# A change to a kernel

A Trainium2 kernel in Tile. Each change is traced through the code before it is run; then its result is given, and at the end why.

## The inputs

From the reference program:

~~~python
kernel_name = 'mk_adj_preln_d4_adj_256_105b7a'
~~~

The reference program's inputs, by name, type and shape:

~~~text
x: float32 [16, 1024, 256]
adj: int32 [1024, 1024]
L0_gnn_W: float32 [256, 256]
L0_gnn_a: float32 [512, 1]
L1_gnn_W: float32 [256, 256]
L1_gnn_a: float32 [512, 1]
L2_gnn_w_qkv: float32 [256, 768]
L2_gnn_ln1_g: float32 [256]
L2_gnn_ln1_b: float32 [256]
L2_gnn_ln2_g: float32 [256]
L2_gnn_ln2_b: float32 [256]
L2_gnn_w1: float32 [256, 256]
L2_gnn_b1: float32 [256]
L2_gnn_w2: float32 [256, 256]
L2_gnn_b2: float32 [256]
L3_gnn_W: float32 [4, 256, 64]
L3_gnn_a: float32 [4, 128]
~~~

## The kernel

This version passes the check below. Parts that the changes do not touch are left out, as marked.

~~~python
import heapq
import itertools
from collections import defaultdict
from contextlib import ExitStack
import concourse.bass as bass
import concourse.tile as tile
from concourse import mybir
from concourse.masks import make_identity
from concourse._compat import with_exitstack
F32 = mybir.dt.float32
BF16 = mybir.dt.bfloat16
U8 = mybir.dt.uint8
I32 = mybir.dt.int32
AF = mybir.ActivationFunctionType
ALU = mybir.AluOpType
AX = mybir.AxisListType
PSUM = bass.MemoryType.PSUM
P = 128
MASKED = -(2.0**100)
START = 3.0e38
EPS = 1e-5
H2 = 8
GAT_HIGH, GAT_LOW = 2.0**45, 2.0**-45
INV_HIGH, INV_LOW = 2.0**80, 2.0**-90
def rows(w):
    return w.rearrange("(k p) f -> p k f", p=P)
def flat(a):
    return a.rearrange("f o -> (f o)")
def one_row(v):
    return v.rearrange("(o f) -> o f", o=1)
def general_path(tc, x, adj, l0_w, l0_a, l1_w, l1_a, w_qkv, ln1_g, ln1_b, ln2_g, ln2_b, w1, b1, w2, b2, l3_w, l3_a, out):
    nc = tc.nc
    B, N, C = x.shape
    NT, KC, HALF = N // P, C // P, 512
    NH, TH = N // HALF, HALF // P
# ... lines 36 to 38 left out
    with ExitStack() as ctx:
        const = ctx.enter_context(tc.tile_pool(name="g_const", bufs=1))
        state = ctx.enter_context(tc.tile_pool(name="g_state", bufs=1))
        work = ctx.enter_context(tc.tile_pool(name="g_work", bufs=2))
        small = ctx.enter_context(tc.tile_pool(name="g_small", bufs=2))
        ps_sc = ctx.enter_context(tc.tile_pool(name="g_ps_sc", bufs=2, space=PSUM))
        ps_tp = ctx.enter_context(tc.tile_pool(name="g_ps_tp", bufs=2, space=PSUM))
        ps_mm = ctx.enter_context(tc.tile_pool(name="g_ps_mm", bufs=2, space=PSUM))
        ident = const.tile([P, P], F32, name="g_ident")
        make_identity(nc, ident)
        minus_half = const.tile([P, NT], F32, name="g_minus_half")
        nc.vector.memset(minus_half, -0.5)
        def spread(v, name):
            t = const.tile([P, v.shape[0]], F32, name=name)
            nc.scalar.dma_start(out=t, in_=one_row(v).to_broadcast([P, v.shape[0]]))
            return t
        def gat_weights(w_heads, a1s, a2s, name):
            heads = len(w_heads)
            hs = C // heads
            wx = const.tile([P, KC, C + heads], F32, name=f"{name}_wx")
            wd = const.tile([P, KC, heads], F32, name=f"{name}_wd")
            for h in range(heads):
                nc.scalar.dma_start(out=wx[:, :, h * hs : (h + 1) * hs], in_=rows(w_heads[h]))
            for h in range(heads):
                for a, to in ((a1s[h], wx[:, :, C + h]), (a2s[h], wd[:, :, h])):
                    ab = work.tile([P, hs], F32, tag="ab", name="g_ab")
                    nc.scalar.dma_start(out=ab, in_=one_row(a).to_broadcast([P, hs]))
                    for k in range(KC):
                        scr = work.tile([P, hs], F32, tag="ab", name="g_scr")
# ... lines 68 to 78 left out
        mask_nz = const.tile([P, NT, N], BF16, name="g_mask_nz")
        mask_pos = const.tile([P, NT, N], BF16, name="g_mask_pos")
        for t in range(NT):
            at = work.tile([P, N], I32, tag="u", name="g_at")
# ... lines 83 to 85 left out
        qkv_sb = const.tile([P, KC, 3 * C], F32, name="g_qkv")
        nc.scalar.dma_start(out=qkv_sb, in_=rows(w_qkv))
        w1_sb = const.tile([P, KC, C], F32, name="g_w1")
        nc.scalar.dma_start(out=w1_sb, in_=rows(w1))
        w2_sb = const.tile([P, KC, C], F32, name="g_w2")
        nc.scalar.dma_start(out=w2_sb, in_=rows(w2))
        b1_sb = const.tile([P, KC, 1], F32, name="g_b1")
        nc.scalar.dma_start(out=b1_sb, in_=b1.rearrange("(k p o) -> p k o", p=P, o=1))
        g1_sb, be1_sb = spread(ln1_g, "g_g1"), spread(ln1_b, "g_be1")
        g2_sb, be2_sb = spread(ln2_g, "g_g2"), spread(ln2_b, "g_be2")
        b2_sb = spread(b2, "g_b2")
        def norm_stats(src):
            stats = small.tile([P, NT, 2], F32, tag="stats", name="g_stats")
            for t in range(NT):
                st = small.tile([P, 6], F32, tag="bn", name="g_st")
                nc.vector.bn_stats(st, src[:, t, :])
                nc.vector.bn_aggr(stats[:, t, :], st)
            r = small.tile([P, NT], F32, tag="rstd", name="g_rstd")
            nc.gpsimd.tensor_scalar(r, stats[:, :, 1], EPS, None, ALU.add)
            nc.gpsimd.tensor_tensor(r, r, minus_half, ALU.pow)
            return stats, r
        def transpose_rows(src, dst, t, func):
            tp = ps_tp.tile([P, KC, P], F32, tag="tp", name="g_tp")
            for k in range(KC):
                nc.tensor.transpose(tp[:, k, :], src[:, k * P : (k + 1) * P], ident)
            nc.scalar.activation(dst[:, :, t * P : (t + 1) * P], tp, func)
        def project(dst, lhsT, rhs):
            for k in range(KC):
                nc.tensor.matmul(dst, lhsT=lhsT[:, k, :], rhs=rhs[:, k, :], start=(k == 0), stop=(k == KC - 1))
        def layer_of(xb, layer):
# ... lines 116 to 123 left out
            hT = state.tile([P, KC, N], F32, tag="hT", name="g_hT")
            y = state.tile([P, NT, C], F32, tag="y", name="g_y")
            for t in range(NT):
                xn = work.tile([P, C], F32, tag="xn", name="g_xn")
# ... lines 128 to 131 left out
            if layer == 2:
                qT = state.tile([P, KC, N], F32, tag="qT", name="g_qT")
                kT = state.tile([P, KC, N], F32, tag="kT", name="g_kT")
                for m in range(2 * KC):
                    for n in range(NH):
                        cols = slice(n * HALF, (n + 1) * HALF)
                        pm = ps_mm.tile([P, HALF], F32, tag="mm", name="g_pm")
                        project(pm, qkv_sb[:, :, m * P : (m + 1) * P], hT[:, :, cols])
                        nc.scalar.copy((qT, kT)[m // KC][:, m % KC, cols], pm)
            v = state.tile([P, NT, C + H3], F32, tag="v", name="g_v")
            for t in range(NT):
                pm = ps_mm.tile([P, HALF], F32, tag="mm", name="g_pm")
                project(pm[:, :width], hT[:, :, t * P : (t + 1) * P], wx)
                nc.scalar.copy(v[:, t, :width], pm[:, :width])
            for h in range(heads):
                if layer != 2:
                    dps = ps_sc.tile([P, N], F32, tag="sc", name="g_dps")
# ... lines 149 to 155 left out
                    dst = work.tile([P, N], F32, tag="dst", name="g_dst")
                    nc.scalar.copy(dst, dps)
                for t in range(NT):
                    u = work.tile([P, N], F32, tag="u", name="g_u")
                    top = small.tile([P, 1], F32, tag="top", name="g_top")
                    neg = small.tile([P, 2], F32, tag="neg", name="g_neg")
                    total = small.tile([P, 1], F32, tag="total", name="g_total")
                    if layer == 2:
                        r0, k = (h * D2) % P, (h * D2) // P
                        sc = ps_sc.tile([P, N], F32, tag="sc", name="g_sc")
# ... lines 166 to 175 left out
                    else:
# ... lines 177 to 180 left out
                        t1 = work.tile([P, N], F32, tag="t1", name="g_t1")
# ... lines 182 to 186 left out
                    pT = work.tile([P, NT, P], F32, tag="pT", name="g_pT")
                    for n in range(NH):
                        tp = ps_tp.tile([P, TH, P], F32, tag="tp", name="g_tpp")
# ... lines 190 to 193 left out
                    av = ps_mm.tile([P, HALF], F32, tag="mm", name="g_av")
                    for j in range(NT):
                        nc.tensor.matmul(av[:, :hs], lhsT=pT[:, j, :], rhs=v[:, j, cols], start=(j == 0), stop=(j == NT - 1))
                    inv = small.tile([P, 1], F32, tag="inv", name="g_inv")
# ... lines 198 to 208 left out
            else:
                for t in range(NT):
                    e = work.tile([P, C], F32, tag="xn", name="g_e")
# ... lines 212 to 215 left out
        def feed_forward(xb, y):
            stats, r = norm_stats(y)
            xT = state.tile([P, KC, N], F32, tag="qT", name="g_xT")
            uT = state.tile([P, KC, N], F32, tag="kT", name="g_uT")
# ... lines 220 to 225 left out
            for m in range(KC):
                for n in range(NH):
                    cols = slice(n * HALF, (n + 1) * HALF)
                    pm = ps_mm.tile([P, HALF], F32, tag="mm", name="g_pm")
                    project(pm, w1_sb[:, :, m * P : (m + 1) * P], xT[:, :, cols])
                    nc.scalar.activation(uT[:, m, cols], pm, AF.Relu, bias=b1_sb[:, m, :])
            for t in range(NT):
                pm = ps_mm.tile([P, HALF], F32, tag="mm", name="g_pm")
# ... lines 234 to 241 left out
        with tc.For_i(0, B, 1) as b:
            xb = state.tile([P, NT, C], F32, tag="x", name="g_x")
            nc.sync.dma_start(out=xb, in_=x[bass.ds(b, 1)].rearrange("o (t p) c -> p (o t) c", p=P))
            for layer in range(4):
                layer_of(xb, layer)
            nc.sync.dma_start(out=out[bass.ds(b, 1)].rearrange("o (t p) c -> p (o t) c", p=P), in_=xb)
def fast_path(tc, bad, x, adj, l0_w, l0_a, l1_w, l1_a, w_qkv, ln1_g, ln1_b, ln2_g, ln2_b, w1, b1, w2, b2, l3_w, l3_a, out):
    nc = tc.nc
    B, N, C = x.shape
    assert B % 2 == 0 and B > 2
    NT, KC, HALF = N // P, C // P, 512
    NH, TH = N // HALF, HALF // P
    D2 = C // H2
    SCALE2 = 1.0 / float(D2) ** 0.5
    H3, _, HS3 = l3_w.shape
    ALPHA = {0: 0.01, 1: 0.2, 3: 0.2}
    HEADS = {0: 1, 1: 1, 2: H2, 3: H3}
    QUAD = P // D2
    ctx = ExitStack()
    with ctx:
        const = ctx.enter_context(tc.tile_pool(name="const", bufs=1))
        state = ctx.enter_context(tc.tile_pool(name="state", bufs=2))
        work = ctx.enter_context(tc.tile_pool(name="work", bufs=2))
        small = ctx.enter_context(tc.tile_pool(name="small", bufs=2))
        ps_sc = ctx.enter_context(tc.tile_pool(name="ps_sc", bufs=2, space=PSUM))
        ps_acc = ctx.enter_context(tc.tile_pool(name="ps_acc", bufs=2, space=PSUM))
        ps_mm = ctx.enter_context(tc.tile_pool(name="ps_mm", bufs=2, space=PSUM))
        ctx.enter_context(tc.manual_schedule())
        xs = {}
        def load_x(b):
            xs[b] = state.tile([P, NT, C], F32, tag="x", name=f"x{b}", bufs=3)
            for n in range(NH):
                ts = slice(n * TH, (n + 1) * TH)
                nc.sync.dma_start(out=xs[b][:, ts, :], in_=x[b, n * HALF : (n + 1) * HALF, :].rearrange("(t p) c -> p t c", p=P))
        load_x(0)
        ident = const.tile([P, P], F32, name="ident")
        make_identity(nc, ident)
        ident_b = const.tile([P, P], BF16, name="ident_b")
        nc.vector.tensor_copy(ident_b, ident)
        minus_half = const.tile([P, 1], F32, name="minus_half")
        nc.vector.memset(minus_half, -0.5)
        def spread(v, name):
            t = const.tile([P, v.shape[0]], F32, name=name)
            nc.sync.dma_start(out=t, in_=one_row(v).to_broadcast([P, v.shape[0]]))
            return t
        def gat_weights(eng, w_heads, a, alpha, name):
            heads = len(w_heads)
            hs = C // heads
            wx = const.tile([P, KC, C + 3 * heads], F32, name=f"{name}_wx")
            for h in range(heads):
                eng.dma_start(out=wx[:, :, h * hs : (h + 1) * hs], in_=rows(w_heads[h]))
            ab = work.tile([P, 2 * C], F32, tag="p", name="ab", bufs=9)
            eng.dma_start(out=ab, in_=one_row(a).to_broadcast([P, 2 * C]))
            def fill(h):
                for half, uses in ((0, ((0, alpha - 1.0),)), (1, ((1, 1.0 - alpha), (2, alpha)))):
                    for part, factor in uses:
                        for k in range(KC):
                            col = C + part * heads + h
                            scr = work.tile([P, HALF], F32, tag="elu", name="scr", bufs=1)
                            nc.vector.scalar_tensor_tensor(
                                scr[:, :hs], wx[:, k, h * hs : (h + 1) * hs], factor,
                                ab[:, (2 * h + half) * hs : (2 * h + half + 1) * hs], ALU.mult, ALU.mult,
                                accum_out=wx[:, k, col : col + 1],
                            )
            return wx, [lambda h=h: fill(h) for h in range(heads)]
        wx0, fill0 = gat_weights(nc.scalar, [l0_w], flat(l0_a), ALPHA[0], "l0")
        edges = [state.tile([P, 2, N], I32, tag="big", name="edges", bufs=4) for _ in range(NT // 2)]
        for t in range(NT):
            nc.sync.dma_start(out=edges[t // 2][:, t % 2, :], in_=adj[t * P : (t + 1) * P, :])
        load_x(1)
        wx1, fill1 = gat_weights(nc.sync, [l1_w], flat(l1_a), ALPHA[1], "l1")
        wx3, fill3 = gat_weights(
            nc.sync, [l3_w[h] for h in range(H3)], l3_a.rearrange("h a -> (h a)"), ALPHA[3], "l3"
        )
        qkv_sb = const.tile([P, KC, 3 * C], F32, name="qkv_sb")
        nc.sync.dma_start(out=qkv_sb, in_=rows(w_qkv))
        load_x(2)
        w1_sb = const.tile([P, KC, C], F32, name="w1_sb")
        nc.sync.dma_start(out=w1_sb, in_=rows(w1))
        w2_sb = const.tile([P, KC, C], F32, name="w2_sb")
        nc.sync.dma_start(out=w2_sb, in_=rows(w2))
        b1_sb = const.tile([P, KC, 1], F32, name="b1_sb")
        nc.sync.dma_start(out=b1_sb, in_=b1.rearrange("(k p o) -> p k o", p=P, o=1))
        g1_sb, be1_sb = spread(ln1_g, "g1_sb"), spread(ln1_b, "be1_sb")
        g2_sb, be2_sb = spread(ln2_g, "g2_sb"), spread(ln2_b, "be2_sb")
        b2_sb = spread(b2, "b2_sb")
        WX = {0: wx0, 1: wx1, 2: qkv_sb[:, :, 2 * C :], 3: wx3}
        mask_nz = const.tile([P, NT, N], U8, name="mask_nz")
        mask_pos = const.tile([P, NT, N], U8, name="mask_pos")
        degree = const.tile([P, 2, NT], F32, name="degree")
        MASKS = ((ALU.not_equal, mask_nz), (ALU.is_gt, mask_pos))
        flags = state.tile([P, NT * C], F32, tag="y", name="flags").bitcast(BF16)
        def mask_of(which, t):
            op, mask = MASKS[which]
            m = flags[:, (t % 4) * N : (t % 4 + 1) * N]
            nc.vector.tensor_scalar(
                m, edges[t // 2][:, t % 2, :], 0.0, 0.0, op, ALU.add, accum_out=degree[:, which, t : t + 1]
            )
            tp = ps_mm.tile([P, NT, P], BF16, tag="mm", name="tp_mask")
            for j in range(NT):
                nc.tensor.transpose(tp[:, j, :], m[:, j * P : (j + 1) * P], ident_b)
            nc.scalar.copy(mask[:, :, t * P : (t + 1) * P], tp)
        gat_seen = const.tile([P, 2, 3 * B], F32, name="gat_seen")
        inv_seen = const.tile([P, 2, B], F32, name="inv_seen")
        stages_t = [const.tile([P, HALF], F32, name=f"turned{i}") for i in range(2)]
        for st in stages_t:
            nc.gpsimd.memset(st, 0.0)
        turned = [0]
        queue = []
        clock = [0.0]
        number = itertools.count()
        def later(delay, fn, pe=0.0, dve=0.0):
            heapq.heappush(queue, (clock[0] + delay, next(number), fn, pe, dve))
        def step():
            due_at, _, fn, pe, dve = heapq.heappop(queue)
            clock[0] = max(clock[0], due_at) + pe
            fn()
            return pe, dve
        def side_work(most_pe, most_dve):
            pe = dve = 0.0
            while queue and queue[0][0] <= clock[0] and pe < most_pe and dve < most_dve:
                more_pe, more_dve = step()
                pe, dve = pe + more_pe, dve + more_dve
        def chain(*steps):
            def link(i):
                delay, fn, pe, dve, free = steps[i]
                def run():
                    if free is not None and not free():
                        later(0.5, run, 0.0, 0.0)
                        return
                    fn()
                    if i + 1 < len(steps):
                        link(i + 1)
                later(delay * haste[0], run, pe, dve)
            link(0)
        haste = [1.0]
        class Ring:
            def __init__(self, bufs, make):
                self.bufs, self.make, self.open = bufs, make, []
            def free(self):
                return len(self.open) < self.bufs or not self.open[-self.bufs][0]
            def take(self):
                assert self.free()
                self.open.append([True])
                return self.make(), self.open[-1]
        rings = {
            "xn": Ring(3, lambda: work.tile([P, C], F32, tag="xn", name="xn", bufs=3)),
            "hT": Ring(4, lambda: state.tile([P, KC, HALF], F32, tag="hT", name="hT", bufs=4)),
        }
        class Stage:
            def __init__(self, layer, b):
                self.layer, self.b, self.ready, self.next = layer, b, False, None
                self.done = 0
                self.heads = HEADS[layer]
                self.hs = C // self.heads
                self.began = False
            def begin(self):
                if self.began:
                    return
                self.began = True
                L = self.layer
                self.hT, self.hT_open = {}, {}
# ... lines 404 to 408 left out
                self.v = state.tile([P, NT, self.heads, self.hs + 1], F32, tag=f"v{place}", name="v", bufs=1)
                if L == 2:
                    self.qT = state.tile([P, KC, N], F32, tag="big", name="qT", bufs=4)
                    self.kT = state.tile([P, KC, N], F32, tag="big", name="kT", bufs=4)
                    self.inv = small.tile([P, NH * 2 * 2, TH, 2], F32, tag="inv2", name="inv2")
                    nc.gpsimd.memset(self.v[:, :, :, self.hs], 1.0)
                else:
                    self.e = small.tile([P, NT, 3 * self.heads], F32, tag="e", name="e", bufs=4)
                if L in (2, 3):
                    self.y = state.tile([P, NT, C], F32, tag="y", name="y")
        def stats_of(src):
            st = small.tile([P, 6], F32, tag="bn", name="st", bufs=3)
            nc.vector.bn_stats(st, src)
            stats = small.tile([P, 2], F32, tag="stats", name="stats", bufs=10)
            nc.vector.bn_aggr(stats, st)
            r = small.tile([P, 1], F32, tag="rstd", name="rstd", bufs=10)
            nc.gpsimd.tensor_scalar(r, stats[:, 1:2], EPS, None, ALU.add)
            nc.gpsimd.tensor_tensor(r, r, minus_half, ALU.pow)
            return stats[:, 0:1], r
        def affine(y, m, r, g, b):
            nc.scalar.activation(y, y, AF.Identity, scale=-1.0, bias=m)
            nc.vector.scalar_tensor_tensor(y, y, r, g, ALU.mult, ALU.mult)
            nc.gpsimd.tensor_tensor(y, b, y, ALU.subtract)
        def transpose_rows(src, dst, t, func, scale=1.0):
            tp = ps_mm.tile([P, KC, P], F32, tag="mm", name="tp")
            for k in range(KC):
                nc.tensor.transpose(tp[:, k, :], src[:, k * P : (k + 1) * P], ident)
            nc.scalar.activation(dst[:, :, t * P : (t + 1) * P], tp, func, scale=scale)
        def project(dst, lhsT, rhs):
            for k in range(KC):
                nc.tensor.matmul(dst, lhsT=lhsT[:, k, :], rhs=rhs[:, k, :], start=(k == 0), stop=(k == KC - 1))
        def way_in(s, t, delay):
            s.begin()
            box = {}
            def stats():
                box["m"], box["r"] = stats_of(xs[s.b][:, t, :])
            def norm():
                xn, box["xn_open"] = rings["xn"].take()
                box["xn"] = xn
                if s.layer in (0, 3):
                    nc.scalar.activation(xn, xs[s.b][:, t, :], AF.Identity, scale=-1.0, bias=box["m"])
                    return
                nc.vector.tensor_scalar(xn, xs[s.b][:, t, :], box["m"], box["r"], ALU.subtract, ALU.mult)
                if s.layer == 2:
                    nc.vector.tensor_scalar(s.y[:, t, :], xn, 0.0, None, ALU.max)
            n, i = t // TH, t % TH
            def turn():
                if i == 0:
                    s.hT[n], s.hT_open[n] = rings["hT"].take()
                transpose_rows(box["xn"], s.hT[n], i, AF.Relu, -1.0 if s.layer in (0, 3) else 1.0)
                box["xn_open"][0] = False
            def values():
                w = WX[s.layer]
                width = w.shape[2]
                pm = ps_mm.tile([P, HALF], F32, tag="mm", name="pm")
                project(pm[:, :width], s.hT[n][:, :, i * P : (i + 1) * P], w)
                heads = pm[:, :C].rearrange("p (h d) -> p h d", h=s.heads)
                if s.layer == 2:
                    nc.scalar.copy(s.v[:, t, :, : s.hs], heads)
                    return
                scale = s.e[:, t, 2 * s.heads :]
                if s.layer in (0, 3):
                    nc.scalar.activation(s.e[:, t, :], pm[:, C:width], AF.Exp, scale=box["r"])
                    both = small.tile([P, s.heads], F32, tag="both", name="both", bufs=3)
                    nc.vector.tensor_scalar(both, scale, box["r"], None, ALU.mult)
                    scale = both
                else:
                    nc.scalar.activation(s.e[:, t, :], pm[:, C:width], AF.Exp)
                if s.heads == 1:
                    nc.scalar.activation(s.v[:, t, 0, :C], pm[:, :C], AF.Identity, scale=scale)
                else:
                    nc.vector.tensor_tensor(
                        s.v[:, t, :, : s.hs], heads, scale.unsqueeze(2).to_broadcast([P, s.heads, s.hs]), ALU.mult
                    )
            def last():
                values()
                s.done += 1
                if s.layer == 2 and i == TH - 1:
                    for m in range(2 * KC):
                        later(0.5 * m, lambda m=m: queries_keys(s, m, n), 1.7)
                elif i == TH - 1:
                    s.hT_open[n][0] = False
                    if s.done == NT:
                        later(1.0, lambda: see_gat(s))
            chain(
                (delay, stats, 0.0, 0.6, None),
                (3.0, norm, 0.0, (0.0, 0.4, 0.7, 0.0)[s.layer], rings["xn"].free),
                (4.0, turn, 0.2, 0.0, rings["hT"].free if i == 0 else lambda: n in s.hT),
                (3.0, last, 0.9, 0.4 if s.layer == 3 else 0.0, lambda: s.done == t),
            )
        def queries_keys(s, m, n):
            cols = slice(n * HALF, (n + 1) * HALF)
            pm = ps_mm.tile([P, HALF], F32, tag="mm", name="pm")
            project(pm, qkv_sb[:, :, m * P : (m + 1) * P], s.hT[n])
            dst = (s.qT, s.kT)[m // KC][:, m % KC, cols]
            nc.scalar.copy(dst, pm)
            if m == 2 * KC - 1:
                s.hT_open[n][0] = False
                s.ready = n == NH - 1
        def see_gat(s):
            H = s.heads
            s.ready = True
            i = {0: 0, 1: B, 3: 2 * B}[s.layer] + s.b
            if H == 1:
                nc.gpsimd.tensor_copy(s.v[:, :, :, s.hs], s.e[:, :, 2 * H :])
            nc.vector.tensor_reduce(gat_seen[:, 0, i : i + 1], s.e, AX.XY, ALU.add)
            nc.vector.tensor_reduce(gat_seen[:, 1, i : i + 1], s.e[:, :, H : 2 * H], AX.XY, ALU.min)
        def gat_front(s, n, h, box):
            H = s.heads
            mask = mask_nz if s.layer == 0 else mask_pos
            cols = slice(n * HALF, (n + 1) * HALF)
            def spread_source():
                rp = ps_sc.tile([P, HALF], F32, tag="sc", name="rp")
                for i in range(TH):
                    nc.tensor.matmul(
                        rp[:, i * P : (i + 1) * P], lhsT=s.e[:, n * TH + i, h : h + 1].to_broadcast([P, P]),
                        rhs=ident, start=True, stop=True,
                    )
                box["r"] = work.tile([P, HALF], F32, tag="r", name="r", bufs=2)
                nc.scalar.copy(box["r"], rp)
            def weights(j):
                if j % 2 == 0:
                    box[j // 2] = work.tile([P, 2, HALF], F32, tag="p", name="p", bufs=9)
                nc.vector.scalar_tensor_tensor(
                    box[j // 2][:, j % 2, :], box["r"], s.e[:, j, H + h : H + h + 1], mask[:, j, cols], ALU.max, ALU.mult
                )
            return [spread_source] + [lambda j=j: weights(j) for j in range(NT)]
        def gat_back(s, n, h, box):
            def group(i, part, parts):
                if part == 0:
                    box["av"] = ps_acc.tile([P, HALF], F32, tag="acc", name="av")
                av = box["av"]
                each = NT // parts
                for j in range(part * each, (part + 1) * each):
                    nc.tensor.matmul(
                        av[:, : s.hs + 1], lhsT=box[j // 2][:, j % 2, i * P : (i + 1) * P], rhs=s.v[:, j, h, :],
                        start=(j == 0), stop=(j == NT - 1),
                    )
                if part == parts - 1:
                    gat_out(s, n * TH + i, h, av)
            parts = 2 if s.heads == 1 else 1
            return [lambda i=i, q=q: group(i, q, parts) for i in range(TH) for q in range(parts)]
        def gat_out(s, t, h, av):
            hs = s.hs
            inv = small.tile([P, 1], F32, tag="inv", name="inv", bufs=4)
            nc.vector.reciprocal(inv, av[:, hs : hs + 1])
            xt = xs[s.b][:, t, :]
            if s.layer == 0:
                o = work.tile([P, C], F32, tag="o", name="o", bufs=2)
                nc.scalar.activation(o, av[:, :C], AF.Relu, scale=inv)
                later(1.0, lambda: nc.gpsimd.tensor_add(xt, xt, o))
                way_in(s.next, t, 3.0)
            elif s.layer == 1:
                ex = work.tile([P, C], F32, tag="o", name="ex", bufs=2)
                o = work.tile([P, C], F32, tag="o", name="o", bufs=2)
                nc.scalar.activation(ex, av[:, :C], AF.Exp, scale=inv)
                nc.scalar.activation(o, av[:, :C], AF.Relu, scale=inv)
                def add():
                    nc.vector.scalar_tensor_tensor(xt, ex, 1.0, xt, ALU.min, ALU.add)
                    nc.vector.scalar_tensor_tensor(xt, o, -1.0, xt, ALU.add, ALU.add)
                later(1.5, add, 0.0, 0.9)
                way_in(s.next, t, 3.0)
        def pair_sources(s, hp, hh):
            h = 2 * hp + hh
            rp = ps_sc.tile([P, N], F32, tag="sc", name="rp2")
            for i in range(NT):
                nc.tensor.matmul(
                    rp[:, i * P : (i + 1) * P], lhsT=s.e[:, i, h : h + 1].to_broadcast([P, P]), rhs=ident,
                    start=True, stop=True,
                )
            if hh == 0:
                s.r[hp] = state.tile([P, 2, N], F32, tag="big", name="r2", bufs=4)
            nc.scalar.copy(s.r[hp][:, hh, :], rp)
        def pair_front(s, hp, j, box):
            H = s.heads
            def weights():
                for hh in range(2):
                    col = H + 2 * hp + hh
                    p = s.p[hp, j, hh] = work.tile([P, N], F32, tag="p", name="p2", bufs=9)
                    nc.vector.scalar_tensor_tensor(
                        p, s.r[hp][:, hh, :], s.e[:, j, col : col + 1], mask_pos[:, j, :], ALU.max, ALU.mult
                    )
            return [weights]
        def pair_back(s, hp, j, box):
            H, hs = s.heads, s.hs
            W = P // (2 * NH)
            def both(matmul):
                for jj in (j // 2 * 2, j // 2 * 2 + 1):
                    for n in range(NH):
                        for hh in range(2):
                            matmul(jj, n, hh, 2 * hp + hh, s.p[hp, jj, hh][:, n * HALF : (n + 1) * HALF])
            def values():
                if j == 0:
                    s.acc = [ps_acc.tile([P, HALF], F32, tag="acc", name="acc2") for _ in range(NH)]
                both(lambda jj, n, hh, h, p: nc.tensor.matmul(
                    s.acc[n][hh * hs : (hh + 1) * hs, :], lhsT=s.v[:, jj, h, :hs], rhs=p,
                    start=(jj == 0), stop=(jj == NT - 1),
                ))
                if j == NT - 2:
                    for n in range(NH):
                        nc.scalar.copy(quarters(s)[:, n, :], s.acc[n])
            def totals():
                if j == 1:
                    s.sums = ps_sc.tile([P, 2, HALF], F32, tag="sc", name="sums")
                both(lambda jj, n, hh, h, p: nc.tensor.matmul(
                    s.sums[(2 * n + hh) * W : (2 * n + hh + 1) * W, 0, :],
                    lhsT=s.e[:, jj, 2 * H + h : 2 * H + h + 1].to_broadcast([P, W]), rhs=p,
                    start=(jj == 0), stop=(jj == NT - 1),
                ))
                if j == NT - 1:
                    pair_out(s, hp)
            return [totals if j % 2 else values]
        def quarters(s):
            return s.y.rearrange("p t c -> p (t c)").rearrange("p (f q) -> p f q", f=2 * NH)
        def pair_out(s, hp):
            hs = s.hs
            W = P // (2 * NH)
            y4 = quarters(s)
            sums = work.tile([P, HALF], F32, tag="elu", name="sums_sb", bufs=1)
            nc.scalar.copy(sums, s.sums[:, 0, :])
            inv = small.tile([P, TH, NH, 2], F32, tag="inv3", name="inv3")
            def turn_sums():
                tp = ps_mm.tile([P, TH, P], F32, tag="mm", name="tps")
                for i in range(TH):
                    nc.tensor.transpose(tp[:, i, :], sums[:, i * P : (i + 1) * P], ident)
                ends = tp.rearrange("p t (g w) -> p t g w", w=W)[:, :, :, 0]
                nc.vector.reciprocal(inv.rearrange("p t n h -> p t (n h)"), ends)
            later(2.0, turn_sums, 0.4, 0.2)
            for n in range(NH):
                ts = slice(n * TH, (n + 1) * TH)
                xo = xs[s.b][:, ts, 2 * hp * hs : 2 * (hp + 1) * hs]
                y3 = y4[:, NH + n, :].rearrange("p (t c) -> p t c", t=TH)
                ex = y4[:, n, :].rearrange("p (t c) -> p t c", t=TH)
                def turn(n=n, y3=y3, xo=xo):
                    tp = ps_mm.tile([P, TH, P], F32, tag="mm", name="tpv")
                    for i in range(TH):
                        nc.tensor.transpose(tp[:, i, :], y4[:, n, i * P : (i + 1) * P], ident)
                    nc.vector.tensor_tensor(
                        y3.rearrange("p t (h d) -> p t h d", h=2), tp.rearrange("p t (h d) -> p t h d", h=2),
                        inv[:, :, n, :].unsqueeze(3).to_broadcast([P, TH, 2, hs]), ALU.mult,
                    )
                    nc.gpsimd.tensor_scalar(xo, xo, -1.0, None, ALU.add)
                def power(ex=ex, y3=y3):
                    nc.scalar.activation(ex, y3, AF.Exp)
                def leave(n=n, ts=ts, ex=ex, y3=y3, xo=xo):
                    nc.vector.scalar_tensor_tensor(xo, y3, 0.0, xo, ALU.max, ALU.add)
                    nc.vector.scalar_tensor_tensor(xo, ex, 1.0, xo, ALU.min, ALU.add)
                    if hp == s.heads // 2 - 1:
                        for t0 in range(n * TH, (n + 1) * TH, TH // 2):
                            nc.sync.dma_start(
                                out=out[s.b, t0 * P : (t0 + TH // 2) * P, :].rearrange("(t p) c -> p t c", p=P),
                                in_=xs[s.b][:, t0 : t0 + TH // 2, :],
                            )
                        if n == NH - 1 and s.b + 3 < B:
                            load_x(s.b + 3)
                chain((3.0 + 1.5 * n, turn, 0.4, 0.7, None), (3.0, power, 0.0, 0.0, None), (3.0, leave, 0.0, 1.4, None))
        def dot_front(s, n, g, j, box):
            def scores():
                cols = slice(n * HALF, (n + 1) * HALF)
                scs = []
                for pair in range(QUAD // 2):
                    sc = ps_sc.tile([P, 2, HALF], F32, tag="sc", name="sc")
                    scs.append(sc)
                    for hh in range(2):
                        r0 = (2 * pair + hh) * D2
                        nc.tensor.matmul(
                            sc[:, hh, :], lhsT=s.kT[r0 : r0 + D2, g, j * P : (j + 1) * P],
                            rhs=s.qT[r0 : r0 + D2, g, cols], start=True, stop=True,
                        )
                for pair, sc in enumerate(scs):
                    p = box[pair] = work.tile([P, 2, HALF], F32, tag="p", name="pe", bufs=9)
                    nc.scalar.activation(p, sc, AF.Exp, scale=SCALE2)
            def masked():
                m = mask_pos[:, j, n * HALF : (n + 1) * HALF].unsqueeze(1).to_broadcast([P, 2, HALF])
                for pair in range(QUAD // 2):
                    nc.vector.tensor_tensor(box[pair], box[pair], m, ALU.mult)
            return [scores, masked]
        def dot_back(s, n, g, j, box):
            def values():
                for pair in range(QUAD // 2):
                    if j == 0:
                        s.acc[pair] = ps_acc.tile([P, HALF], F32, tag="acc", name="acc")
# ... lines 691 to 700 left out
        def dot_out(s, n, g, pair, acc):
# ... lines 702 to 709 left out
            def turn():
                tp = ps_mm.tile([P, TH, P], F32, tag="mm", name="tpo")
                for i in range(TH):
                    nc.tensor.transpose(tp[:, i, :used], st[:used, i * P : (i + 1) * P], ident[:used, :used])
                halves = tp.rearrange("p t (hh d) -> p t hh d", hh=2)
                nc.vector.reciprocal(inv, halves[:, :, :, D2])
                z = work.tile([P, TH, 2, D2], F32, tag="z", name="z", bufs=2)
                nc.vector.tensor_tensor(
                    z, halves[:, :, :, :D2], inv.unsqueeze(3).to_broadcast([P, TH, 2, D2]), ALU.mult
                )
                yt = s.y[:, ts, c0 : c0 + 2 * D2]
                nc.gpsimd.tensor_add(yt, yt, z.rearrange("p t hh d -> p t (hh d)"))
            def see():
                nc.vector.tensor_reduce(inv_seen[:, 0, s.b : s.b + 1], s.inv, AX.XYZ, ALU.add)
                nc.vector.tensor_reduce(inv_seen[:, 1, s.b : s.b + 1], s.inv, AX.XYZ, ALU.min)
            def last():
                turn()
                s.turned += 1
                if s.turned % (KC * QUAD // 2) == 0:
                    feed_forward(s, n)
                    if n == NH - 1:
                        later(1.0, see, 0.0, 0.5)
            later(3.0, last, 0.4, 0.7)
        def feed_forward(s, n):
            T_of = {"turned": 0}
            for i in range(TH):
                t = n * TH + i
                yt = s.y[:, t, :]
                box = {}
                def stats(yt=yt, box=box):
                    box["m"], box["r"] = stats_of(yt)
                def norm(yt=yt, box=box):
                    affine(yt, box["m"], box["r"], g1_sb, be1_sb)
                def turn(yt=yt, i=i):
                    if i == 0:
                        T_of["x"], T_of["x_open"] = rings["hT"].take()
                    transpose_rows(yt, T_of["x"], i, AF.Copy)
                    nc.gpsimd.tensor_add(yt, yt, b2_sb)
                def turned(turn=turn):
                    turn()
                    T_of["turned"] += 1
                    if T_of["turned"] == TH:
                        chain((2.5, lambda: first(0), 1.7, 0.0, rings["hT"].free), (0.5, lambda: first(1), 1.7, 0.0, None))
                chain(
                    (2.0, stats, 0.0, 0.6, None), (3.0, norm, 0.0, 0.5, None),
                    (4.0, turned, 0.2, 0.0, rings["hT"].free if i == 0 else lambda: "x" in T_of),
                )
            def first(m):
                pm = ps_mm.tile([P, HALF], F32, tag="mm", name="pm")
                project(pm, w1_sb[:, :, m * P : (m + 1) * P], T_of["x"])
                if m == 0:
                    T_of["u"], T_of["u_open"] = rings["hT"].take()
                nc.scalar.activation(T_of["u"][:, m, :], pm, AF.Relu, bias=b1_sb[:, m, :])
                if m == KC - 1:
                    T_of["x_open"][0] = False
                    for i in range(TH):
                        finish(n * TH + i, i)
            def finish(t, i):
                box = {}
                def second():
                    yt = s.y[:, t, :]
                    pm = ps_mm.tile([P, HALF], F32, tag="mm", name="pm")
                    project(pm[:, :C], T_of["u"][:, :, i * P : (i + 1) * P], w2_sb)
                    nc.vector.tensor_add(yt, yt, pm[:, :C])
                    box["m"], box["r"] = stats_of(yt)
                    T_of["used"] = T_of.get("used", 0) + 1
                    if T_of["used"] == TH:
                        T_of["u_open"][0] = False
                def norm():
                    yt, xt = s.y[:, t, :], xs[s.b][:, t, :]
                    affine(yt, box["m"], box["r"], g2_sb, be2_sb)
                    nc.gpsimd.tensor_add(xt, xt, yt)
                    way_in(s.next, t, 3.0)
                chain((2.5, second, 0.9, 1.0, None), (3.0, norm, 0.0, 0.5, None))
        by_key = {(layer, b): Stage(layer, b) for layer in range(4) for b in range(B)}
        for (layer, b), s in by_key.items():
            s.next = by_key.get((layer + 1, b))
            s.acc, s.r, s.p, s.turned, s.left = {}, {}, {}, 0, 0
        def keys_of(s):
            if s.layer == 2:
                return [(n, g, j) for n in range(NH) for g in range(KC) for j in range(NT)]
            if s.layer == 3:
                return [(hp, j) for hp in range(s.heads // 2) for j in range(NT)]
            return [(n, h) for n in range(NH) for h in range(s.heads)]
        order = [(0, 0), (0, 1), (1, 0), (1, 1)]
        for b in range(0, B, 2):
            order += [(2, b), (2, b + 1), (3, b), (0, b + 2), (3, b + 1), (0, b + 3), (1, b + 2), (1, b + 3)]
        sequence = [(by_key[key], k) for key in order if key in by_key for k in keys_of(by_key[key])]
        PARTS = {2: (dot_front, dot_back), 3: (pair_front, pair_back)}
        items = []
        for s, key in sequence:
            box = {}
            front, back = PARTS.get(s.layer, (gat_front, gat_back))
            items.append((s, key, front(s, *key, box), back(s, *key, box)))
        slots = [(i, fn) for i, (_, _, _, back) in enumerate(items) for fn in back]
        first_slot = {}
        for at_slot, (i, _) in enumerate(slots):
            first_slot.setdefault(i, at_slot)
        due, after = defaultdict(list), defaultdict(list)
        early = []
        for i, (s, key, front, _) in enumerate(items):
            first = first_slot[i]
            if s.layer == 2:
                due[first - 2].append((s, front[0]))
                after[first - 2].append((s, front[1]))
            elif s.layer == 3:
                hp, j = key
                if j == 0:
                    for hh in range(2):
                        due[first - 5 + 2 * hh].append((s, lambda s=s, hp=hp, hh=hh: pair_sources(s, hp, hh)))
                after[first - 3].append((s, front[0]))
            else:
                before = items[i - 1][0] if i else s
                lead = 0 if before.next is s else 3 if before.layer == 3 else 8
                for f, piece in enumerate(front):
                    slot = first - lead + f * lead // len(front)
                    (early if slot < 0 else due[slot]).append((s, piece))
        def settle(s):
            while not s.ready:
                assert queue
                step()
        for t in range(NT):
            way_in(by_key[0, 0], t, 1.0 * t)
        for piece in fill0:
            piece()
        settle(by_key[0, 0])
        for t in range(TH):
            mask_of(0, t)
        for s, piece in early:
            piece()
        for t in range(TH, NT):
            mask_of(0, t)
        for i, piece in enumerate(fill1 + fill3):
            later(0.5 + 1.5 * i, piece, 0.6, 1.3)
        for t in range(NT):
            later(20.0 + 3.0 * t, lambda t=t: mask_of(1, t), 0.6, 1.3)
        opens = {}
        for (s, _, _, _), (after_it, _, _, _) in zip(items, items[1:]):
            if s is not after_it and after_it.layer == 0:
                opens[s] = after_it
        for at_slot, (i, fn) in enumerate(slots):
            s = items[i][0]
            if s in opens:
# ... lines 853 to 855 left out
            haste[0] = 0.6 if s.layer < 2 else 1.0
            for fs, piece in due[at_slot]:
                settle(fs)
                piece()
            fn()
            for fs, piece in after[at_slot]:
                settle(fs)
                piece()
            clock[0] += {2: 3.0, 3: 2.8}.get(s.layer, 1.75)
            if s.layer == 2:
# ... lines 866 to 874 left out
                  (degree.rearrange("p w t -> p (w t)"), 1.0, ALU.is_ge))
        ok = const.tile([P, len(checks)], F32, name="ok")
        for i, (seen, bound, op) in enumerate(checks):
            held = small.tile([P, 3 * B], F32, tag="held", name="held")[:, : seen.shape[1]]
            nc.vector.tensor_scalar(held, seen, bound, None, op)
            nc.vector.tensor_reduce(ok[:, i : i + 1], held, AX.X, ALU.min)
        broken = const.tile([P, 2], F32, name="broken")
        nc.vector.tensor_reduce(broken[:, 0:1], ok, AX.X, ALU.min)
        nc.vector.tensor_scalar(broken[:, 0:1], broken[:, 0:1], -1.0, 1.0, ALU.mult, ALU.add)
        nc.vector.memset(broken[:, 1:2], 1.0)
        count = ps_mm.tile([P, HALF], F32, tag="mm", name="count")
        nc.tensor.matmul(count[:1, :1], lhsT=broken[:, 0:1], rhs=broken[:, 1:2], start=True, stop=True)
        nc.vector.tensor_copy(bad, count[:1, :1])
@with_exitstack
def kernel_body(ctx: ExitStack, tc: tile.TileContext, *args):
    nc = tc.nc
    flag = ctx.enter_context(tc.tile_pool(name="flag", bufs=1))
    bad = flag.tile([1, 1], I32, name="bad")
    fast_path(tc, bad, *args)
    found = nc.values_load(bad[0:1, 0:1], min_val=0, max_val=P)
    with tc.If(found > 0):
        general_path(tc, *args)
_INS = [
# ... lines 898 to 901 left out
def kernel(**inputs):
# ... lines 903 to 909 left out
    for name in _INS:
        a = _np.ascontiguousarray(inputs[name])
        arrays[f"in_{name}_dram"] = a
        args.append(nc.dram_tensor(f"in_{name}_dram", a.shape, _mybir.dt.from_np(a.dtype), kind="ExternalInput").ap())
    shape = inputs["x"].shape
    args.append(nc.dram_tensor("out_0_dram", shape, _mybir.dt.from_np(_np.dtype("float32")), kind="ExternalOutput").ap())
# ... lines 916 to 920 left out
~~~

## The check

Each version is built for the chip and then run in the instruction-level simulator with its race detector on. The run must end, and the outputs must be finite and agree with the reference within bounds. A version can fail by a data race, a semaphore race, a deadlock, NaN or inf, wrong values, a read of memory that it has not written, or a refusal by the build. The simulator fills memory that was never written with NaN and refuses most reads of bytes that still belong to an earlier tile. Tile gives a tile its slot at its first write; tiles of one tag take their slots in the order in which the code first writes them, while other ready work may be reordered; a deadlock over slots is found when the kernel is built.

## Change 1, to the kernel above

~~~diff
--- before.py
+++ after.py
@@ -263,6 +263,7 @@
         state = ctx.enter_context(tc.tile_pool(name="state", bufs=2))
         work = ctx.enter_context(tc.tile_pool(name="work", bufs=2))
         small = ctx.enter_context(tc.tile_pool(name="small", bufs=2))
+        dram = ctx.enter_context(tc.tile_pool(name="dram", bufs=2, space=bass.MemoryType.DRAM))
         ps_sc = ctx.enter_context(tc.tile_pool(name="ps_sc", bufs=2, space=PSUM))
         ps_acc = ctx.enter_context(tc.tile_pool(name="ps_acc", bufs=2, space=PSUM))
         ps_mm = ctx.enter_context(tc.tile_pool(name="ps_mm", bufs=2, space=PSUM))
@@ -324,7 +325,20 @@
         nc.sync.dma_start(out=b1_sb, in_=b1.rearrange("(k p o) -> p k o", p=P, o=1))
         g1_sb, be1_sb = spread(ln1_g, "g1_sb"), spread(ln1_b, "be1_sb")
         g2_sb, be2_sb = spread(ln2_g, "g2_sb"), spread(ln2_b, "be2_sb")
-        b2_sb = spread(b2, "b2_sb")
+        b2_row = work.tile([P, 2 * C], F32, tag="p", name="b2_row", bufs=9)
+        nc.sync.dma_start(out=b2_row[:, :C], in_=one_row(b2).to_broadcast([P, C]))
+        b2_col = const.tile([P, KC, 1], F32, name="b2_col")
+        nc.sync.dma_start(out=b2_col, in_=b2.rearrange("(k p o) -> p k o", p=P, o=1))
+        def fold_bias():
+            nc.vector.tensor_add(be1_sb, be1_sb, b2_row[:, :C])
+            for m in range(KC):
+                pm = ps_mm.tile([P, HALF], F32, tag="mm", name="pm_b")
+                for k in range(KC):
+                    nc.tensor.matmul(
+                        pm[:, :1], lhsT=w1_sb[:, k, m * P : (m + 1) * P], rhs=b2_col[:, k, :],
+                        start=(k == 0), stop=(k == KC - 1),
+                    )
+                nc.vector.tensor_tensor(b1_sb[:, m, :], b1_sb[:, m, :], pm[:, :1], ALU.subtract)
         WX = {0: wx0, 1: wx1, 2: qkv_sb[:, :, 2 * C :], 3: wx3}
         mask_nz = const.tile([P, NT, N], U8, name="mask_nz")
         mask_pos = const.tile([P, NT, N], U8, name="mask_pos")
@@ -419,16 +433,15 @@
         def stats_of(src):
             st = small.tile([P, 6], F32, tag="bn", name="st", bufs=3)
             nc.vector.bn_stats(st, src)
-            stats = small.tile([P, 2], F32, tag="stats", name="stats", bufs=10)
+            stats = small.tile([P, 2], F32, tag="stats", name="stats", bufs=8)
             nc.vector.bn_aggr(stats, st)
-            r = small.tile([P, 1], F32, tag="rstd", name="rstd", bufs=10)
+            r = small.tile([P, 1], F32, tag="rstd", name="rstd", bufs=8)
             nc.gpsimd.tensor_scalar(r, stats[:, 1:2], EPS, None, ALU.add)
             nc.gpsimd.tensor_tensor(r, r, minus_half, ALU.pow)
             return stats[:, 0:1], r
         def affine(y, m, r, g, b):
-            nc.scalar.activation(y, y, AF.Identity, scale=-1.0, bias=m)
-            nc.vector.scalar_tensor_tensor(y, y, r, g, ALU.mult, ALU.mult)
-            nc.gpsimd.tensor_tensor(y, b, y, ALU.subtract)
+            nc.vector.scalar_tensor_tensor(y, y, m, g, ALU.subtract, ALU.mult)
+            nc.vector.scalar_tensor_tensor(y, y, r, b, ALU.mult, ALU.add)
         def transpose_rows(src, dst, t, func, scale=1.0):
             tp = ps_mm.tile([P, KC, P], F32, tag="mm", name="tp")
             for k in range(KC):
@@ -508,6 +521,8 @@
         def see_gat(s):
             H = s.heads
             s.ready = True
+            if s.layer == 3:
+                pair_sources(s)
             i = {0: 0, 1: B, 3: 2 * B}[s.layer] + s.b
             if H == 1:
                 nc.gpsimd.tensor_copy(s.v[:, :, :, s.hs], s.e[:, :, 2 * H :])
@@ -568,17 +583,21 @@
                     nc.vector.scalar_tensor_tensor(xt, o, -1.0, xt, ALU.add, ALU.add)
                 later(1.5, add, 0.0, 0.9)
                 way_in(s.next, t, 3.0)
-        def pair_sources(s, hp, hh):
-            h = 2 * hp + hh
-            rp = ps_sc.tile([P, N], F32, tag="sc", name="rp2")
-            for i in range(NT):
-                nc.tensor.matmul(
-                    rp[:, i * P : (i + 1) * P], lhsT=s.e[:, i, h : h + 1].to_broadcast([P, P]), rhs=ident,
-                    start=True, stop=True,
-                )
-            if hh == 0:
+        def pair_sources(s):
+            H = s.heads
+            tp = ps_mm.tile([P, HALF], F32, tag="mm", name="tpr")
+            turned = tp[: NT * 3 * H, :P]
+            nc.tensor.transpose(turned, s.e.rearrange("p t c -> p (t c)"), ident)
+            rows_sb = small.tile([NT * 3 * H, P], F32, tag="rows", name="rows_sb", bufs=1)
+            nc.vector.tensor_copy(rows_sb, turned)
+            kept = dram.tile([H, NT, P], F32, tag="kept", name="kept")
+            for t in range(NT):
+                nc.sync.dma_start(out=kept[:, t, :], in_=rows_sb[3 * t * H : 3 * t * H + H, :])
+            for hp in range(H // 2):
                 s.r[hp] = state.tile([P, 2, N], F32, tag="big", name="r2", bufs=4)
-            nc.scalar.copy(s.r[hp][:, hh, :], rp)
+                for hh in range(2):
+                    row = kept[2 * hp + hh].rearrange("t q -> (t q)").rearrange("(o f) -> o f", o=1)
+                    nc.sync.dma_start(out=s.r[hp][:, hh, :], in_=row.to_broadcast([P, N]))
         def pair_front(s, hp, j, box):
             H = s.heads
             def weights():
@@ -647,12 +666,12 @@
                         y3.rearrange("p t (h d) -> p t h d", h=2), tp.rearrange("p t (h d) -> p t h d", h=2),
                         inv[:, :, n, :].unsqueeze(3).to_broadcast([P, TH, 2, hs]), ALU.mult,
                     )
-                    nc.gpsimd.tensor_scalar(xo, xo, -1.0, None, ALU.add)
                 def power(ex=ex, y3=y3):
                     nc.scalar.activation(ex, y3, AF.Exp)
+                    nc.scalar.activation(ex, ex, AF.Relu, scale=-1.0, bias=1.0)
                 def leave(n=n, ts=ts, ex=ex, y3=y3, xo=xo):
                     nc.vector.scalar_tensor_tensor(xo, y3, 0.0, xo, ALU.max, ALU.add)
-                    nc.vector.scalar_tensor_tensor(xo, ex, 1.0, xo, ALU.min, ALU.add)
+                    nc.vector.tensor_tensor(xo, xo, ex, ALU.subtract)
                     if hp == s.heads // 2 - 1:
                         for t0 in range(n * TH, (n + 1) * TH, TH // 2):
                             nc.sync.dma_start(
@@ -744,14 +763,13 @@
                     if i == 0:
                         T_of["x"], T_of["x_open"] = rings["hT"].take()
                     transpose_rows(yt, T_of["x"], i, AF.Copy)
-                    nc.gpsimd.tensor_add(yt, yt, b2_sb)
                 def turned(turn=turn):
                     turn()
                     T_of["turned"] += 1
                     if T_of["turned"] == TH:
                         chain((2.5, lambda: first(0), 1.7, 0.0, rings["hT"].free), (0.5, lambda: first(1), 1.7, 0.0, None))
                 chain(
-                    (2.0, stats, 0.0, 0.6, None), (3.0, norm, 0.0, 0.5, None),
+                    (2.0, stats, 0.0, 0.6, None), (3.0, norm, 0.0, 1.0, None),
                     (4.0, turned, 0.2, 0.0, rings["hT"].free if i == 0 else lambda: "x" in T_of),
                 )
             def first(m):
@@ -780,7 +798,7 @@
                     affine(yt, box["m"], box["r"], g2_sb, be2_sb)
                     nc.gpsimd.tensor_add(xt, xt, yt)
                     way_in(s.next, t, 3.0)
-                chain((2.5, second, 0.9, 1.0, None), (3.0, norm, 0.0, 0.5, None))
+                chain((2.5, second, 0.9, 1.0, None), (3.0, norm, 0.0, 1.0, None))
         by_key = {(layer, b): Stage(layer, b) for layer in range(4) for b in range(B)}
         for (layer, b), s in by_key.items():
             s.next = by_key.get((layer + 1, b))
@@ -814,9 +832,8 @@
                 after[first - 2].append((s, front[1]))
             elif s.layer == 3:
                 hp, j = key
-                if j == 0:
-                    for hh in range(2):
-                        due[first - 5 + 2 * hh].append((s, lambda s=s, hp=hp, hh=hh: pair_sources(s, hp, hh)))
+                if key == (0, 0):
+                    due[first - 6].append((s, lambda: None))
                 after[first - 3].append((s, front[0]))
             else:
                 before = items[i - 1][0] if i else s
@@ -839,8 +856,8 @@
             piece()
         for t in range(TH, NT):
             mask_of(0, t)
-        for i, piece in enumerate(fill1 + fill3):
-            later(0.5 + 1.5 * i, piece, 0.6, 1.3)
+        for i, piece in enumerate(fill1 + [fold_bias] + fill3):
+            later(0.5 + 1.0 * i, piece, 0.6, 1.3)
         for t in range(NT):
             later(20.0 + 3.0 * t, lambda t=t: mask_of(1, t), 0.6, 1.3)
         opens = {}
@@ -875,7 +892,7 @@
                   (degree.rearrange("p w t -> p (w t)"), 1.0, ALU.is_ge))
         ok = const.tile([P, len(checks)], F32, name="ok")
         for i, (seen, bound, op) in enumerate(checks):
-            held = small.tile([P, 3 * B], F32, tag="held", name="held")[:, : seen.shape[1]]
+            held = small.tile([P, 3 * B], F32, tag="held", name="held", bufs=1)[:, : seen.shape[1]]
             nc.vector.tensor_scalar(held, seen, bound, None, op)
             nc.vector.tensor_reduce(ok[:, i : i + 1], held, AX.X, ALU.min)
         broken = const.tile([P, 2], F32, name="broken")
~~~

### Trace

1. Hunks in order.
 - A DRAM pool `dram`, bufs=2.
 - `b2_sb` gone; `b2_row` (work, tag "p", 9 slots), `b2_col` (const) and `fold_bias` (tag "mm", writes `be1_sb`, `b1_sb`) new.
 - `stats`/`rstd` 10 -> 8 slots; `affine` becomes two VectorE operations.
 - `see_gat` calls `pair_sources(s)` for layer 3, which now goes PE transpose -> `rows_sb` -> `kept` in DRAM -> broadcast DMA into `r2` (tag "big", 4 slots).
 - ELU in `pair_out` rewritten.
 - The b2 add after `transpose_rows` removed; two cost estimates changed.
 - The `due` entries at `first - 5` and `first - 3` are replaced by an empty piece at `first - 6`, for key (0, 0) only.
 - Fill spacing 1.5 -> 1.0, with `fold_bias` second; `held` gets bufs=1.

2. Sizes. `tp_mask` is [P, NT, P] BF16 in one "mm" slot, and `sc` holds 2 x 512 fp32. With N = 1024 and C = 256: NT=8, NH=2, TH=4, KC=2, D2=32, QUAD=4. `s.acc[n][hh * hs : ...]` fills 128 partitions with two heads, so hs=64 and H3=4. PSUM stays 4 + 2 + 2 = 8 banks. SBUF per partition: 1024 bytes of `b2_sb` leave, 512 of `rows` and a padded `b2_col` arrive, and small slots shrink. There is no growth.

3. `affine`. Old: t = m - y, then t·r·g, then b - that, giving (y-m)·r·g + b. New: `(y, y, m, g, subtract, mult)` gives (y-m)·g, then ·r + b. These are equal. m and r are [P,1] SBUF scalars and g, b are [P,C]; all are legal on VectorE. Tile waits on the in-place read after write and on r from GpSimd.

4. Bias folding. The residual needs LN + b2, and `be1_sb + b2_row` gives that. The FFN input then carries the extra b2, so its preactivation gains w1ᵀ·b2. `fold_bias` computes `lhsT=w1_sb[:, k, m*P:(m+1)*P]`, `rhs=b2_col[:, k, :]`, k=0 with start and k=1 with stop: exactly (w1ᵀb2) for block m in pm[:, :1]. It is subtracted from `b1_sb[:, m, :]`, shaped [P,1] like pm[:, :1]. One operand is PSUM and one is SBUF, which the Trainium skill's PSUM page permits. Could an FFN use precede the fold? The fold is queued at 1.5 before any slot, while the first FFN follows the 32 slots of layer 0 and more. The DMAs into `w1_sb`, `b1_sb`, `be1_sb` and `b2_col` are in the preamble. Each name is written before it is read.

5. Tag "p", 9 slots. Write order: ab(l0), ab(l1), ab(l3), b2_row, then item 0's four tiles, 8 in all. ab(l0) ends with `fill0`. Item 1 has first=8, lead=8 and 9 pieces, so f*8//9 gives its j=0,2,4,6 tiles at slots 0, 2, 4, 6. Item 0's four stay until slot 7. At slot 6 the demand is 4 + 4 = 8, so at most one of ab(l1), ab(l3), b2_row may remain. Are fill1 (0.5) and the fold (1.5) emitted by then? The clock has risen by at least 1.75 per slot, at least 10.5 by slot 6, and `side_work` pops earliest due first. The fill3 pieces are due 2.5 to 5.5, also earlier than slot 6. The `side_work` call and its limits lie in omitted lines; nothing printed holds these back. Six pieces over six preceding slots need only one per slot. If reuse were strictly cyclic, item 1's fourth tile would need ab(l3), which ends at the 5.5 piece, still before 10.5. The suspicion of a slot cycle has no printed support, but the margin is thinner than before.

6. New `pair_sources`. `s.e` is [128, 8, 12]; "p t c -> p (t c)" gives [128, 96], so the transpose output is [96, 128] = `tp[:96, :128]`, fp32, in one bank. Are all 96 columns written? `values` writes `s.e[:, t, :]` from `pm[:, C:width]`, 12 wide, for each t, and `see_gat` is queued only at `s.done == NT`. Yes.
 Row 12t + h is source head h of block t. DMA t=0 takes rows 0:4, t=3 takes 36:40, t=7 takes 84:88, each to `kept[:, t, :]` of shape [4,128]. Reading `kept[2*hp+hh]` as (t q) yields column t*128+q. The old matmul spread `s.e[p, i, h]` to column i*128+p, the same map.

7. DRAM ordering. The Trainium skill's DMA page says two DMAs on one queue are not ordered and a reader must await the writer's completion semaphore. `kept` is a pool tile, so Tile records the eight writes and puts waits before the four broadcast reads. The second use of `rows_sb` (bufs=1) waits for the eight reading DMAs, all emitted earlier. The readers of `kept` are emitted in the same function. No access is unordered.

8. Tag "big", 4 slots. `r2` for both hp is now written at `see_gat`, earlier than before. For (3,0), `see_gat` needs all rows of (2,0) through the FFN, including n=1, which follows every dot item; all q/k reads of batch 0 are emitted. The live ones are qT, kT of batch 1 plus two r2: 4. For (3,1), all of (2,1) is emitted, so r2 of batches 0 and 1 make 4. Next q/k of batch 2 come from way_in out of (1,2), after (3,0) and (3,1). The last batch is the same with no successor. So each wait points to an instruction already emitted, even when a DMA blocks the SP queue behind it.

9. Readiness. Could `pair_front` see no `s.r[hp]`? `after[first-3]` calls `settle`, and `ready` is set in the same `see_gat` call that runs `pair_sources`, so both keys exist. `due[first-6]` only settles sooner. For (3,b+1) that slot lies in (0,b+2), after (2,b+1).

10. `rstd` with 8 slots. Opening: way_in(0,0) takes stats at 0..7 and the first `values` comes at 10, so exactly 8 are held, which fits. In (3,b): FFN bursts take 4 and release them at norm, then 4 layer-3 entries live 10 units; layer-0 entries overlap, but their pacing is in omitted lines. Slots come from a free pool, so the burst of `second` has released before the way_in stats 6 later. About 6 live at once is an estimate, below 8. This closes only as likely.

11. ELU. `ex = exp(y)`, then Relu(1 - ex); max(y,0) + xo - relu(1-ex) = x + max(y,0) + min(ex,1) - 1. It matches without the removed -1 on xo. In the algebra alone, an overflowed exp would give relu(-inf)=0. `bias=1.0` is an immediate, which the ScalarE page allows. `leave` follows `power` in the chain, and the tile waits cover ex.

12. `held` with one slot: each of its two readers is emitted before the next write. The line that ended the old ps_sc use by sources removes pressure only; the new "mm" tile is consumed at once by `tensor_copy`.

13. Weighing. The algebra, indices, shapes and first writes all agree. The riskiest new access is the broadcast read of `kept`, closed by its being a pool tile whose eight writes Tile tracks. What remains possible is a slot cycle in "p" or "rstd", dependent on omitted pacing. The forecast is that the version passes.

Verdict before the run: it passes the check (chance of passing: 77 in 100).

### Result

The version passed the check. It also gave the right result on a Trainium2 chip.

## Why change 1 passed

A near version deadlocked:

~~~text
DeadlockException: Deadlock detected!
Tile scr_161 (needed by I-162, InstTensorScalarPtr from kernel.py::302) is waiting for a slot of tag 'elu' of pool 'work' (bufs=1); all of that tag's slots are held by b2_row_145.
If the tiles on a line above must be live at the same time, raise bufs= for their tag or give some of them another tag.
  line 933, in kernel: with _tile.TileContext(nc) as tc:
~~~

From that version to this one:

~~~diff
--- before.py
+++ after.py
@@ -326,5 +326,5 @@
         g1_sb, be1_sb = spread(ln1_g, "g1_sb"), spread(ln1_b, "be1_sb")
         g2_sb, be2_sb = spread(ln2_g, "g2_sb"), spread(ln2_b, "be2_sb")
-        b2_row = work.tile([P, HALF], F32, tag="elu", name="b2_row", bufs=1)
+        b2_row = work.tile([P, 2 * C], F32, tag="p", name="b2_row", bufs=9)
         nc.sync.dma_start(out=b2_row[:, :C], in_=one_row(b2).to_broadcast([P, C]))
         b2_col = const.tile([P, KC, 1], F32, name="b2_col")
@@ -858,5 +858,5 @@
             mask_of(0, t)
         for i, piece in enumerate(fill1 + [fold_bias] + fill3):
-            later(0.5 + 1.5 * i, piece, 0.6, 1.3)
+            later(0.5 + 1.0 * i, piece, 0.6, 1.3)
         for t in range(NT):
             later(20.0 + 3.0 * t, lambda t=t: mask_of(1, t), 0.6, 1.3)
~~~

The easiest place to break is the temporary `b2_row`. Its DMA is written in the preamble, but its only reader is `nc.vector.tensor_add(be1_sb, be1_sb, b2_row[:, :C])` in `fold_bias`, queued by `later` only after `for piece in fill0: piece()`.

The near version put `b2_row` in tag "elu" with `bufs=1`, the tag of `scr` in `fill`. Its message says `scr_161` waits for that slot while `b2_row_145` holds it. `scr_161` is likely the first `fill0` tile, the first `scr` the code writes. The slot could be released only after `fold_bias`, which the code writes later on the same engine, and `tc.manual_schedule()` keeps each engine in the written order: a cycle found while building. The rule that tiles of one tag are first written in code order is stated with the check. The old `b2_sb` was safe in its own `const` allocation.

Here `b2_row` is in tag "p", `bufs=9`. Ahead of the slots come three `ab` tiles, `b2_row` and the four early tiles of item 0: eight. Item 1 adds tiles at slots 0, 2, 4 and 6. Item 0's first two tiles are last read in slot 6 and its other two in slot 7, so all four are still held when item 1's fourth tile is written. By slot 6, then, at most one of the four preamble tiles may remain. The `ab` of l0 is read by `fill0`, already emitted; `later(0.5 + 1.0 * i, piece, 0.6, 1.3)` queues the readers of the other three at 0.5 to 5.5, against at least 10.5 of clock gained by slot 6. The `side_work` call is not printed; the built version shows that the slots suffice. The tag and the spacing changed together; the tag alone was not run.

The trace in hindsight. Step 5 decided it: it counted the nine "p" slots against the readers' due times. It never named "elu", the tag whose single slot made the near version deadlock.

Step 9 is false in "For (3,b+1) that slot lies in (0,b+2)" for the last pair: `if key in by_key` drops (0,b+2), so the slot lies in (3,b), still after (2,b+1). Step 5 is false in "Item 0's four stay until slot 7": group(3, 0), in slot 6, is the last reader of the tiles for j 0 to 3, and only the other two last to slot 7; its count of 8 at slot 6 still holds. Step 12 is false in "each of its two readers": each `held` tile has one writer, `tensor_scalar`, and one reader, `tensor_reduce`.

Steps 5 and 10 rested on left-out pacing lines, and step 10's "About 6 live at once" was a guess. The pass settles that neither "p" nor "rstd" deadlocks in this build; it does not confirm the estimate. The chip result was right as reported.

To carry over. Under `tc.manual_schedule()`, when a constant becomes a temporary in a shared tag, list that tag's first writes in code order, and check that its last reader is emitted before a later tile needs its slot; with `bufs=1`, no other tile of the tag may be first written in between on that reader's engine.
